# A change to a kernel

A Trainium2 kernel in raw Bass. Each change is traced through the code before it is run; then its result is given, and at the end why.

## The inputs

From the reference program:

~~~python
kernel_name = 'mk_sandwich_d1_jaxref_r4_1c79d3'
~~~

The reference program's inputs, by name, type and shape:

~~~text
L0_attn_hidden_states: float32 [4, 1024, 256]
L0_attn_Wq: float32 [256, 256]
L0_attn_Wk: float32 [256, 256]
L0_attn_fc1_w: float32 [16, 1]
L0_attn_fc1_b: float32 [16]
L0_attn_fc2_w: float32 [256, 16]
L0_attn_fc2_b: float32 [256]
L0_ffn_gate_w: float32 [256, 8]
L0_ffn_gate_b: float32 [8]
L0_ffn_w1: float32 [8, 256, 1024]
L0_ffn_b1: float32 [8, 1024]
L0_ffn_w2: float32 [8, 1024, 256]
L0_ffn_b2: float32 [8, 256]
~~~

## The kernel

This version passes the check below. Parts that the changes do not touch are left out, as marked.

~~~python
from contextlib import ExitStack
import numpy as np
import concourse.bass as bass
from concourse import mybir
F32 = mybir.dt.float32
F32R = mybir.dt.float32r
BF16 = mybir.dt.bfloat16
I32 = mybir.dt.int32
U32 = mybir.dt.uint32
ALU = mybir.AluOpType
ACT = mybir.ActivationFunctionType
AX_X = mybir.AxisListType.X
P = 128
EPS = 1e-5
RSQRT_MAGIC = float(0x5F3759DF)
MASKED = -1e30
B, L, D = 4, 1024, 256
NT = B * L
KC = D // P
TB = L // P
TT = NT // P
INNER = 16
HK = INNER + 1
HID = 64
NE, F = 8, 1024
FC = F // P
TM = 256
TPE = NT // TM
MAXG = 2 * NT // TM + NE
AHEAD = 2
SG = 4
SPLITS = 4
WQ = FC * D // SPLITS
STEPS = TT // SG
DONE_STEPS = (B - 1) * TB // SG
REGION = NT + TM
XW = D + 4
ONE = 1
NP = NE + 2
C_END, C_TILES, C_ROW = 0, NE, NE + NP
ID_AT, NEXT_AT = 11, 14
WORD_MAX = (1 << 17) - 1
TAB = 64 + TPE
C_ALL = C_ROW + TAB
BATCH_SENT = 2 * TB * 16
SP_ENDS = 4
END_SENT = NE * 16
SEND_FIRST = (6, 8, 11)
RSQRT_LINKS = 10
LN1_LINKS = 1 + RSQRT_LINKS
ROPE_LINKS = 3
HID_LINKS = 3
MID_LINKS = RSQRT_LINKS + 1 + 1 + RSQRT_LINKS
FIRST = 6
ROUTE_LINKS = 11
def hold(eng, sem, value, passed):
    eng.wait_ge(sem, value)
    eng.sem_inc(passed, 1)
class Chain:
    def __init__(self, eng, sem, done, links, passed=None):
        self.eng, self.sem, self.done, self.links, self.n, self.passed = eng, sem, done, links, 0, passed
    def __call__(self, ins, own=False):
        self.n += 1
        ins.then_inc(self.sem, 1)
        self.eng.wait_ge(self.sem, self.done * self.links + self.n)
        if own:
            self.eng.sem_inc(self.passed, 1)
    def end(self):
        assert self.n == self.links, (self.n, self.links)
def rsqrt(ch, out, var, work):
    dve = ch.eng
    v, y, t = work
    ch(dve.tensor_scalar(v, var, EPS, None, ALU.add))
    ch(dve.tensor_scalar(y.bitcast(I32), v.bitcast(I32), -0.5, RSQRT_MAGIC, ALU.mult, ALU.add))
    ch(dve.tensor_tensor(t, y, y, ALU.mult))
    ch(dve.tensor_tensor(t, t, v, ALU.mult))
    ch(dve.tensor_scalar(out, t, 0.375, -1.25, ALU.mult, ALU.add))
    ch(dve.tensor_tensor(t, t, out, ALU.mult))
    ch(dve.scalar_tensor_tensor(out=y, in0=t, scalar=1.875, in1=y, op0=ALU.add, op1=ALU.mult))
    ch(dve.tensor_tensor(t, y, y, ALU.mult))
    ch(dve.scalar_tensor_tensor(out=t, in0=t, scalar=-0.5, in1=v, op0=ALU.mult, op1=ALU.mult))
    ch(dve.scalar_tensor_tensor(out=out, in0=t, scalar=1.5, in1=y, op0=ALU.add, op1=ALU.mult))
def build(nc, x_in, wqT, wkT, fc1_w, fc1_b, fc2_wT, fc2_b, low_rows, gate_w, gate_b, w1, b1T, w2, b2,
          cos_t, sin_t, ident_c, mask_c, tri_c, out):
    x_rows = x_in.rearrange("b l d -> (b l) d")
    out_rows = out.rearrange("b l d -> (b l) d")
    sorted_x = nc.dram_tensor("sorted_x", [NE * REGION, XW], F32).ap()
    sum_y = nc.dram_tensor("sum_y", [NT + TM, D], F32).ap()
    with ExitStack() as ctx:
        def sb(name, shape, dt, c=ctx):
            return c.enter_context(nc.sbuf_tensor(name, shape, dt))
        def sem(name, c=ctx):
            return c.enter_context(nc.semaphore(name))
        x_all = sb("x_all", [P, TT, D], F32)
        ident = sb("ident", [P, P], F32)
        b2_all = sb("b2_all", [P, NE, D], F32)
        b1_all = sb("b1_all", [P, NE, FC], F32)
        b1_now = [sb(f"b1_now{i}", [P, FC], F32) for i in range(2)]
        iota_e = sb("iota_e", [P, NE], F32)
        steer = sb("steer", [1, C_ALL], I32)
        w_stage = [sb(f"w_stage{i}", [P, 2, FC * D], F32) for i in range(2)]
        with ExitStack() as wctx:
            w_hi0 = sb("w_hi0", [P, 2, FC * D], F32R, wctx)
            w_lo0 = sb("w_lo0", [P, 2, FC * D], F32R, wctx)
        z = [sb(f"z{s}", [P, SG, D], F32) for s in range(STEPS)]
        weights_in = [[sem(f"w{i + 1}_in{par}") for i in range(2)] for par in range(2)]
        w_hi_ready = [sem("w1_hi_ready"), sem("w2_hi_ready")]
        w_split = [sem("w1_split"), sem("w2_split")]
        xt = sb("xt", [P, TM // P, XW], F32)
        xrow = sb("xrow", [P, TB, XW], F32)
        fill = sb("fill", [P, TM // P, XW], F32)
        slot_i = sb("slot_i", [P, 2 * TB], I32)
        fwarm = sb("fwarm", [P, 16], F32)
        rows_sent = sem("rows_sent")
        tile_in = sem("tile_in")
        b1_taken = sem("b1_taken")
        passed = sem("passed")
        def load_first(sp, e, par):
            sp.dma_start(w_stage[par][:, 0, :].rearrange("p (k f) -> p k f", k=KC),
                         w1[bass.ds(e, 1), :, :].rearrange("e (k p) f -> p (e k) f", p=P)
                         ).then_inc(weights_in[par][0], 16)
        def load_second(sp, e, par):
            sp.dma_start(w_stage[par][:, 1, :].rearrange("p (c d) -> p c d", c=FC),
                         w2[bass.ds(e, 1), :, :].rearrange("e (c p) d -> p (e c) d", p=P)
                         ).then_inc(weights_in[par][1], 16)
        def send_rows(pool, which, rows):
            for i in which:
                pool.indirect_dma_start(
                    out=sorted_x, out_offset=bass.IndirectOffsetOnAxis(ap=slot_i[:, i:i + 1], axis=0),
                    in_=rows[:, i % TB, :], in_offset=None).then_inc(rows_sent, 16)
        def high_piece(act, e, par, i, q):
            act.activation(w_hi[par][:, i, q * WQ:(q + 1) * WQ], w_stage[par][:, i, q * WQ:(q + 1) * WQ],
                           ACT.Copy).then_inc(w_hi_ready[i], 1)
        def low_piece(dve, e, par, i, q):
            piece = slice(q * WQ, (q + 1) * WQ)
            dve.wait_ge(w_hi_ready[i], e * SPLITS + q + 1)
            low = dve.tensor_tensor(w_lo[par][:, i, piece], w_stage[par][:, i, piece],
                                    w_hi[par][:, i, piece].bitcast(F32), ALU.subtract)
            if q == SPLITS - 1:
                low.then_inc(w_split[i], 1)
        def take_b1(act, place, e, par):
            if type(place) is not int or place > 0:
                act.wait_ge(b1_taken, place)
            act.activation(b1_now[par][:], b1_all[:, bass.ds(e, 1), :].rearrange("p e c -> p (e c)"),
                           ACT.Copy).then_inc(b1_taken, 1)
        block = ctx.enter_context(nc.Block())
        with ExitStack() as actx:
            def sa(name, shape, dt):
                return sb(name, shape, dt, actx)
            def pa(name, shape, dt):
                return actx.enter_context(nc.psum_tensor(name, shape, dt))
            xn = sa("xn", [P, TB, D], F32)
            xT_hi = sa("xT_hi", [P, KC, L], F32R)
            xT_lo = sa("xT_lo", [P, KC, L], F32R)
            qk = sa("qk", [P, 2, KC, L], BF16)
            with ExitStack() as rctx:
                rope_a = sb("rope_a", [P, 2, L], BF16, rctx)
                rope_b = sb("rope_b", [P, 2, L], BF16, rctx)
                qkr = sb("qkr", [P, 2, KC, L], BF16, rctx)
            xrow_last = sa("xrow_last", [P, TB, XW], F32)
            sa("pad_roped", [P, 4 * L - TB * XW], F32)
            wqk_hi = sa("wqk_hi", [P, KC, 2, D], F32R)
            wqk_lo = sa("wqk_lo", [P, KC, 2, D], F32R)
            cos_sb = sa("cos_sb", [P, L], BF16)
            sin_sb = sa("sin_sb", [P, L], BF16)
            identb = sa("identb", [P, P], BF16)
            mask = sa("mask", [P, P], BF16)
            tri = sa("tri", [P, P], BF16)
            ones = sa("ones", [P, P], BF16)
            fc1w = sa("fc1w", [P, INNER], F32)
            fc1b = sa("fc1b", [P, INNER], F32)
            fc2 = sa("fc2", [P, D], F32)
            fc2_stats = sa("fc2_stats", [P, 6], F32)
            fc2_mv = sa("fc2_mv", [P, 2], F32)
            fc2c = sa("fc2c", [P, D], F32)
            fc2_hi = sa("fc2_hi", [P, D], F32R)
            fc2_parts = sa("fc2_parts", [P, D], F32R)
            lowrow = sa("lowrow", [P, 1], F32)
            gatew = sa("gatew", [P, KC, NE], F32)
            gateb = sa("gateb", [NE, 1], F32)
            ids_i = sa("ids_i", [P, TT], I32)
            ids = sa("ids", [P, TT], F32)
            place = sa("place", [P, 1], F32)
            iota_i = sa("iota_i", [P, NE], I32)
            fill_i = sa("fill_i", [P, TM // P], I32)
            stats = sa("stats", [P, TB, 6], F32)
            mv = sa("mv", [P, TB, 2], F32)
            rstd = sa("rstd", [P, TB], F32)
            shift = sa("shift", [P, TB], F32)
            nwork = sa("nwork", [P, 3, TB], F32)
            probs = sa("probs", [P, L], BF16)
            osum = sa("osum", [P, TB], F32)
            hid16 = sa("hid16", [P, TB, INNER], F32)
            hid = sa("hid", [P, TB, HID], F32)
            hidT = sa("hidT", [P, TB // 2, P], F32R)
            mstats = sa("mstats", [P, TB, 6], F32)
            mmv = sa("mmv", [P, TB, 2], F32)
            mrstd = sa("mrstd", [P, 2, TB], F32)
            mshift = sa("mshift", [P, TB], F32)
            mwork = sa("mwork", [P, 3, TB], F32)
            x3T = sa("x3T", [P, KC, L], F32)
            wqk = x3T[:].rearrange("p k n -> p (k n)")[:, 0:KC * 2 * D].rearrange("p (k i d) -> p k i d", k=KC, i=2)
            logitsT = sa("logitsT", [NE, 2, 512], F32)
            top8 = sa("top8", [P, TB, 8], F32)
            idx8 = sa("idx8", [P, TB, 8], U32)
            idxf = sa("idxf", [P, 2, TB], F32)
            onehot = sa("onehot", [P, 2, TB, NE], F32)
            chosen = sa("chosen", [P, TB, NE], BF16)
            scan_in = sa("scan_in", [P, NE, TB + 1], F32)
            scan_keep = sa("scan_keep", [P, NE, TB + 1], F32)
            carry = sa("carry", [P, NE, TB + 1], F32)
            pos = sa("pos", [P, TB, NE], F32)
            slot_w = sa("slot_w", [P, 2, TB, NE], F32)
            slot = sa("slot", [P, 2 * TB], F32)
            gdiff = sa("gdiff", [P, TB], F32)
            gexp = sa("gexp", [P, TB], F32)
            gden = sa("gden", [P, TB], F32)
            cnt = sa("cnt", [P, 6, NP], F32)
            cnt_i = sa("cnt_i", [P, 2, NP], I32)
            gm = sa("gm", [P, 4, NP], F32)
            gcol = sa("gcol", [P, 4], F32)
            gword = sa("gword", [P, 1], F32)
            ends = sa("ends", [P, NP], F32)
            done = sa("done", [P, NP], F32)
            regions = sa("regions", [P, NE], F32)
            row0 = sa("row0", [P, NP], F32)
            row_from = sa("row_from", [P, NP], F32)
            order = sa("order", [P, NP + 1], F32)
            picks = sa("picks", [P, NP], F32)
            perm = sa("perm", [P, NP, NE], F32)
            picked = sa("picked", [P, NP, NE], F32)
            id_word = sa("id_word", [P, NP], F32)
            cut_i = sa("cut_i", [P, 2], I32)
            held = sa("held", [P, NE], F32)
            most = sa("most", [P, 8], F32)
            busy_i = sa("busy_i", [P, 8], U32)
            pT = pa("pT", [P, 2, 512], F32)
            pP = pa("pP", [P, 2, 512], F32)
            pS = pa("pS", [P, 4, 512], F32)
            pA = pS[:, :, :].rearrange("p b (u d) -> p (b u) d", d=D)
            pLogT = pP[0:NE]
            pLog = pT[:, 0, 0:TB * NE]
            pWord = pP[0:1, 0, 0:P]
            pRank = pP[:, 1, 0:TB * NE]
            pTot = pP[:, 1, TB * NE:2 * TB * NE]
        with ExitStack() as ectx:
            def se(name, shape, dt):
                return sb(name, shape, dt, ectx)
            def pe_sum(name, shape, dt):
                return ectx.enter_context(nc.psum_tensor(name, shape, dt))
# ... lines 251 to 261 left out
            dest = se("dest", [P, TM // P], I32)
            y_mean = se("y_mean", [P, TM // P], F32)
            weight_ahead = se("weight_ahead", [P, TM // P], F32)
            dest_ahead = se("dest_ahead", [P, TM // P], I32)
            se("pad_weights1", [P, 2 * D - 72 + TB * XW], F32)
            y_ahead = se("y_ahead", [P, TM // P, D], F32)
            fsum = se("fsum", [P, TT], F32)
            frstd = se("frstd", [P, TT], F32)
            fwork = se("fwork", [P, 3, TT], F32)
            se("pad_rows_ahead", [P, 12 * D - TB * XW - 2 * D - 5 * TT + 432], F32)
            w_hi1 = se("w_hi1", [P, 2, FC * D], F32R)
            w_lo1 = se("w_lo1", [P, 2, FC * D], F32R)
            pL = pe_sum("pL", [P, 4, 512], F32)
            pX = pe_sum("pX", [P, KC, TM], F32)
            pY = pe_sum("pY", [P, 2, 512], F32)
        w_hi, w_lo = (w_hi0, w_hi1), (w_lo0, w_lo1)
        x_first = [sem("x_first0"), sem("x_first1")]
        x_second = sem("x_second")
        x_rest = sem("x_rest")
        ident_in = sem("ident_in")
        wqk_in = sem("wqk_in")
        consts_in = sem("consts_in")
        b2_in = sem("b2_in")
        tables_in = sem("tables_in")
        pool_set = sem("pool_set")
        set_up = sem("set_up")
        x_measured = sem("x_measured")
        ln1_link = sem("ln1_link")
        xn_stats = sem("xn_stats")
        xn_ready = sem("xn_ready")
        xn_turned = sem("xn_turned")
        xT_hi_ready = sem("xT_hi_ready")
        xT_ready = sem("xT_ready")
        projected = sem("projected")
        qk_ready = sem("qk_ready")
        rope_link = sem("rope_link")
        roped = sem("roped")
        scored = sem("scored")
        summed = sem("summed")
        mid_link = sem("mid_link")
        hid_link = sem("hid_link")
        fc2_link = sem("fc2_link")
        attn_measured = sem("attn_measured")
        attn_aggregated = sem("attn_aggregated")
        hid_ready = sem("hid_ready")
        hid_turned = sem("hid_turned")
        hidT_ready = sem("hidT_ready")
        mlp_done = sem("mlp_done")
        attn_added = sem("attn_added")
        x3_stats = sem("x3_stats")
        x3_ready = sem("x3_ready")
        x3_turned = sem("x3_turned")
        x3T_ready = sem("x3T_ready")
        logitsT_done = sem("logitsT_done")
        logitsT_ready = sem("logitsT_ready")
        logits_done = sem("logits_done")
        route_link = sem("route_link")
        gdiff_ready = sem("gdiff_ready")
        gexp_ready = sem("gexp_ready")
        chosen_ready = sem("chosen_ready")
        ranked = sem("ranked")
        ranks_read = sem("ranks_read")
        rows_ready = sem("rows_ready")
        rows_left = sem("rows_left")
        steer_link = sem("steer_link")
        steer_ready = sem("steer_ready")
        ends_ready = sem("ends_ready")
        words_ready = sem("words_ready")
        words_turned = sem("words_turned")
        ends_filled = sem("ends_filled")
        sums_cleared = sem("sums_cleared")
        tile_turned = sem("tile_turned")
        tag_saved = sem("tag_saved")
        xeT_hi_ready = sem("xeT_hi_ready")
        xeT_ready = sem("xeT_ready")
        l1_done = sem("l1_done")
        h_ready = sem("h_ready")
        h_hi_ready = sem("h_hi_ready")
        h_split = sem("h_split")
        l2_done = sem("l2_done")
        tag_link = sem("tag_link")
        y_added = sem("y_added")
        y_ready = sem("y_ready")
        y_meant = sem("y_meant")
        y_sent = sem("y_sent")
        y_left = sem("y_left")
        busy_link = sem("busy_link")
        busiest_known = sem("busiest_known")
        order_link = sem("order_link")
        plan_link = sem("plan_link")
        CONSTS = 6 + 12
        TAG_LINKS = 2
        pXa = [pT[:, i, :].rearrange("p (k n) -> p k n", k=KC) for i in (1, 0)]
        pYa = [pT[:, 1, :].rearrange("p (i d) -> p i d", d=D), pS[:, 1:3, 0:D]]
        weights_ahead = [weight_ahead, weight]
        dests_ahead = [dest_ahead, dest]
        ys_ahead = [y_ahead, y]
        def l1_bank(g, bk):
            return pP[:, 1 - bk % 2, :] if g == 0 else pS[:, bk, :]
        def turn_rows(pe, g):
            pe.wait_ge(tile_in, 16 * (g + 1))
            for k in range(KC):
                for i in range(TM // P):
                    mm = pe.transpose(pX[:, k, i * P:(i + 1) * P], xt[:, i, k * P:(k + 1) * P], ident[:])
            mm.then_inc(tile_turned, 1)
        def lower_rows(dve, g, turned):
            dve.wait_ge(xeT_hi_ready, g + 1)
            dve.tensor_tensor(xeT_lo[:], turned, xeT_hi[:].bitcast(F32), ALU.subtract).then_inc(xeT_ready, 1)
        def save_tag(dve, g):
            dve.wait_ge(tile_in, 16 * (g + 1))
            dve.tensor_copy(tag[:], xt[:, :, D:XW]).then_inc(tag_saved, 1)
        def busiest(eng):
            return eng.value_load(busy_i[0:1, 0:1].bitcast(I32), min_val=0, max_val=NE - 1)
        def fill_ends(eng, experts):
            for e in experts:
                end = eng.value_load(steer[0:1, C_END + e:C_END + e + 1], min_val=e * REGION,
                                     max_val=e * REGION + NT)
                eng.dma_start(sorted_x[bass.ds(end, TM), :].rearrange("(p a) c -> p a c", p=P),
                              fill[:]).then_inc(ends_filled, 16)
        @block.sync
        def _(sp):
            for h in range(2):
                sp.dma_start(x_all[:, h * TB // 2:(h + 1) * TB // 2, :],
                             x_rows[h * L // 2:(h + 1) * L // 2, :].rearrange("(t p) d -> p t d", p=P)
                             ).then_inc(x_first[h], 16)
            sp.dma_start(ident[:], ident_c).then_inc(ident_in, 16)
            for i, w in enumerate((wqT, wkT)):
                sp.dma_start(wqk[:, :, i, :], w.rearrange("(k p) d -> p k d", p=P)).then_inc(wqk_in, 16)
            sp.dma_start(x_all[:, TB:2 * TB, :], x_rows[L:2 * L, :].rearrange("(t p) d -> p t d", p=P)
                         ).then_inc(x_second, 16)
            for dst, src in ((fc1w[:], fc1_w.rearrange("i o -> o i").to_broadcast([P, INNER])),
                             (fc1b[:], fc1_b.rearrange("(o i) -> o i", o=1).to_broadcast([P, INNER])),
                             (gatew[:], gate_w.rearrange("(k p) e -> p k e", p=P)),
                             (gateb[:], gate_b.rearrange("(e o) -> e o", o=1)),
                             (lowrow[:], low_rows),
                             (b1_all[:], b1T)):
                sp.dma_start(dst, src).then_inc(consts_in, 16)
            for j in range(2):
                for i in range(3):
                    at = HID * j + HK * i
                    sp.dma_start(fc2[at:at + INNER, :], fc2_wT).then_inc(consts_in, 16)
                    sp.dma_start(fc2[at + INNER:at + HK, :],
                                 fc2_b.rearrange("(o d) -> o d", o=1)).then_inc(consts_in, 16)
            for b in range(2, B):
                sp.dma_start(x_all[:, b * TB:(b + 1) * TB, :],
                             x_rows[b * L:(b + 1) * L, :].rearrange("(t p) d -> p t d", p=P)).then_inc(x_rest, 16)
            sp.dma_start(b2_all[:].rearrange("p e d -> p (e d)"),
                         b2.rearrange("e d -> (e d)").rearrange("(o n) -> o n", o=1).to_broadcast([P, NE * D])
                         ).then_inc(b2_in, 16)
            sp.wait_ge(pool_set, 8)
            sp.dma_start(sum_y.rearrange("(t p) d -> p t d", p=P),
                         fill[:, 0:1, 0:D].to_broadcast([P, TT + TM // P, D])
                         ).then_inc(sums_cleared, 16)
            sp.sem_inc(ends_filled, ONE)
            sp.wait_ge(busiest_known, 1)
            e0 = busiest(sp)
            load_first(sp, e0, 0)
            load_second(sp, e0, 0)
            e1 = sp.value_load(busy_i[0:1, 2:3].bitcast(I32), min_val=0, max_val=NE - 1)
            load_first(sp, e1, 1)
            load_second(sp, e1, 1)
            sp.wait_ge(rows_sent, AHEAD * BATCH_SENT)
            for g in range(AHEAD):
                if g > 0:
                    sp.wait_ge(tile_turned, g)
                    sp.wait_ge(tag_saved, g)
                sp.dma_start(xt[:], sorted_x[bass.ds(e0 * REGION + g * TM, TM), :].rearrange("(a p) c -> p a c", p=P)
                             ).then_inc(tile_in, 16)
            sp.wait_ge(ends_ready, 1)
            fill_ends(sp, range(SP_ENDS))
        def scatter_rows(pool, i, rows, to):
            pool.indirect_dma_start(
                out=sum_y, out_offset=bass.IndirectOffsetOnAxis(ap=to[:, i:i + 1], axis=0),
                in_=rows[:, i, :], in_offset=None,
                compute_op=ALU.add).then_inc(y_sent, 16)
        @block.gpsimd
        def _(pool):
            def scatter_ahead(pool, g):
                for i in range(TM // P):
                    pool.wait_ge(y_ready, 2 * g + i + 1)
                    scatter_rows(pool, i, ys_ahead[g], dests_ahead[g])
            pool.sem_inc(rows_left, ONE)
            for dst, src in ((cos_sb, cos_t), (sin_sb, sin_t), (mask, mask_c), (tri, tri_c)):
                pool.dma_start(dst[:], src).then_inc(tables_in, 16)
            pool.memset(ones[:], 1.0).then_inc(pool_set, 1)
            pool.memset(hid[:], 0.0).then_inc(pool_set, 1)
            pool.memset(fill[:], 0.0).then_inc(pool_set, 1)
            pool.iota(ids_i[:], pattern=[[1, TT]], base=0, channel_multiplier=TT).then_inc(pool_set, 1)
            pool.iota(iota_i[:], pattern=[[1, NE]], base=0, channel_multiplier=0).then_inc(pool_set, 1)
            pool.iota(fill_i[:], pattern=[[1, TM // P]], base=NT, channel_multiplier=TM // P).then_inc(pool_set, 1)
            pool.wait_ge(pool_set, 6)
            pool.tensor_copy(fill[:, :, D], fill_i[:]).then_inc(pool_set, 1)
            pool.memset(fill[:, :, D + 1:D + 2], -1.0).then_inc(pool_set, 1)
            with pool.Fori(0, B - 1) as b:
                hold(pool, rows_ready, b + 1, passed)
                send_rows(pool, range(2 * TB), xrow)
                hold(pool, rows_sent, (b + 1) * BATCH_SENT, rows_left)
            pool.sem_inc(y_left, ONE)
            pool.wait_ge(sums_cleared, 16)
            pool.wait_ge(rows_ready, B)
            send_rows(pool, range(SEND_FIRST[0]), xrow_last)
            scatter_ahead(pool, 0)
            send_rows(pool, range(SEND_FIRST[0], SEND_FIRST[1]), xrow_last)
            hold(pool, y_sent, 32, y_left)
            scatter_ahead(pool, 1)
            send_rows(pool, range(SEND_FIRST[1], SEND_FIRST[2]), xrow_last)
            hold(pool, y_sent, 64, y_left)
            send_rows(pool, range(SEND_FIRST[2], 2 * TB), xrow_last)
        @block.scalar
        def _(act):
            act.sem_inc(gexp_ready, ONE)
            def norm_x(b):
                act.wait_ge(xn_stats, b + 1)
                act.wait_ge(xn_turned, b * 4)
                for t in range(TB):
                    act.activation(xn[:, t, :], x_all[:, b * TB + t, :], ACT.Identity, bias=shift[:, t:t + 1],
                                   scale=rstd[:, t:t + 1]).then_inc(xn_ready, 1)
            def turn_hi(b):
                act.wait_ge(projected, b * 8)
                for n in range(2 * KC):
                    h, k = n // KC, n % KC
                    act.wait_ge(xn_turned, b * 4 + n + 1)
                    act.activation(xT_hi[:, k, h * 512:(h + 1) * 512], pT[:, n % 2, :],
                                   ACT.Copy).then_inc(xT_hi_ready, 1)
            def take_qk(b, roped_before, split_from=8):
                act.wait_ge(roped, 2 * roped_before)
                for n in range(8):
                    h, i, m = n // 4, (n // 2) % 2, n % 2
                    act.wait_ge(projected, b * 8 + n + 1)
                    act.activation(qk[:, i, m, h * 512:(h + 1) * 512], pP[:, n % 2, :],
                                   ACT.Copy).then_inc(qk_ready, 1)
                    if n >= split_from:
                        piece = n - split_from
                        if piece % SPLITS == 0:
                            act.wait_ge(weights_in[0][piece // SPLITS], 16)
                        high_piece(act, 0, 0, piece // SPLITS, piece % SPLITS)
            def sum_exps(b, tiles):
                act.wait_ge(hid_ready, b + ONE)
                for t in tiles:
                    act.wait_ge(scored, b * TB + t + 1)
                    act.wait_ge(summed, b * TB + t)
                    n = (t + 1) * P
                    act.activation(probs[:, 0:n],
                                   pS[:, 2 * (t % 2):2 * (t % 2) + 2, :].rearrange("p b n -> p (b n)")[:, 0:n],
                                   ACT.Exp, scale=1.0 / D ** 0.5,
                                   accum_out=osum[:, t:t + 1]).then_inc(summed, 1)
            def take_hid(c):
                act.wait_ge(hid_turned, c + 1 + ONE)
                act.activation(hidT[:].rearrange("p g n -> p (g n)"), pT[:, 0, :],
                               ACT.Copy).then_inc(hidT_ready, 1)
            def turn_hi_ahead(g):
                act.wait_ge(tile_turned, g + 1)
                act.activation(xeT_hi[:], pXa[g], ACT.Copy).then_inc(xeT_hi_ready, 1)
            def inner_ahead(g):
                if g > 0:
                    act.wait_ge(h_split, 4 * g + ONE)
                for bk in range(4):
                    act.wait_ge(l1_done, 4 * g + bk + 1)
                    for i in range(2):
                        c = 2 * bk + i
                        a = act.activation(h[:, c, :], l1_bank(g, bk)[:, i * TM:(i + 1) * TM], ACT.Gelu,
                                           bias=b1_now[0][:, c:c + 1])
                    a.then_inc(h_ready, 1)
            def norm_x3(c, ahead=False):
                act.wait_ge(x3_stats, c + 1)
                if not ahead:
                    act.wait_ge(rows_left, c + ONE)
                out = xrow_last if ahead else xrow
                def rows(h):
                    for t in range(4 * h, 4 * h + 4):
                        act.activation(out[:, t, 0:D], x_all[:, c * TB + t, :], ACT.Identity,
                                       bias=mshift[:, t:t + 1],
                                       scale=mrstd[:, 1, t:t + 1]).then_inc(x3_ready, 1)
                rows(0)
                if ahead:
                    rows(1)
                for h in range(2):
                    if h == 1 and not ahead:
                        rows(1)
                    for k in range(KC):
                        act.wait_ge(x3_turned, c * 4 + KC * h + k + 1)
                        act.activation(x3T[:, k, h * 512:(h + 1) * 512], pT[:, k, :],
                                       ACT.Copy).then_inc(x3T_ready, 1)
                act.wait_ge(logits_done, c)
                for h in range(2):
                    act.wait_ge(logitsT_done, c * 2 + h + 1)
                    act.activation(logitsT[:, h, :], pLogT[:, h, :], ACT.Identity,
                                   bias=gateb[:, 0:1]).then_inc(logitsT_ready, 1)
            def weigh(c):
                act.wait_ge(gdiff_ready, c + 1)
                act.activation(gexp[:], gdiff[:], ACT.Exp).then_inc(gexp_ready, 1)
            norm_x(0)
            turn_hi(0)
            take_qk(0, 0)
            act.wait_ge(consts_in, 16 * CONSTS)
            sum_exps(0, range(TB))
            def batch(j, split_from=8):
                take_hid(j)
                norm_x(j + 1)
                turn_hi(j + 1)
                take_qk(j + 1, j + 1, split_from)
                norm_x3(j)
                sum_exps(j + 1, range(FIRST))
                weigh(j)
                sum_exps(j + 1, range(FIRST, TB))
            with act.Fori(0, B - 2) as j:
                batch(j)
            batch(B - 2, 2)
            for piece in range(6, 2 * SPLITS):
                high_piece(act, 0, 0, piece // SPLITS, piece % SPLITS)
            turn_hi_ahead(0)
            take_hid(B - 1)
            act.activation(warm[:, 0:1], iota_e[:, 0:1], ACT.Gelu)
            act.wait_ge(busiest_known, 1)
            take_b1(act, 0, busiest(act), 0)
            act.wait_ge(b1_taken, 1)
            inner_ahead(0)
            turn_hi_ahead(1)
            norm_x3(B - 1, ahead=True)
            act.activation(warm[:, 1:2], iota_e[:, 0:1], ACT.Exp)
            weigh(B - 1)
            inner_ahead(1)
        @block.tensor
        def _(pe):
            pe.sem_inc(hid_turned, ONE)
            pe.sem_inc(l2_done, ONE)
            def turn_x(b):
                for n in range(2 * KC):
                    h, k = n // KC, n % KC
                    if n >= 2:
                        pe.wait_ge(xT_ready, b * 4 + n - 1)
                    for u in range(4):
                        t = 4 * h + u
                        if k == 0:
                            pe.wait_ge(xn_ready, b * TB + t + 1)
                        mm = pe.transpose(pT[:, n % 2, u * P:(u + 1) * P], xn[:, t, k * P:(k + 1) * P], ident[:])
                    mm.then_inc(xn_turned, 1)
            def project(b, routed):
                pe.wait_ge(ranks_read, routed + ONE)
                for n in range(8):
                    h, i, m = n // 4, (n // 2) % 2, n % 2
                    pe.wait_ge(xT_ready, b * 4 + 2 * (h + 1))
                    if n >= 2:
                        pe.wait_ge(qk_ready, b * 8 + n - 1)
                    tok = slice(h * 512, (h + 1) * 512)
                    mo = slice(m * P, (m + 1) * P)
                    for k in range(KC):
                        for w, x in ((wqk_lo, xT_hi), (wqk_hi, xT_hi), (wqk_hi, xT_lo)):
                            mm = pe.matmul(pP[:, n % 2, :], w[:, k, i, mo], x[:, k, tok],
                                           start=(k == 0 and w is wqk_lo), stop=(k == KC - 1 and x is xT_lo))
                    mm.then_inc(projected, 1)
            def score(b, tiles):
                pe.wait_ge(attn_added, b * TB)
                for t in tiles:
                    if t == tiles[0]:
                        pe.wait_ge(roped, 2 * b + (1 if tiles[-1] < TB // 2 else 2))
                    if t >= 2:
                        pe.wait_ge(summed, b * TB + t - 1)
                    keys = (t + 1) * P
                    for a in range(0, keys, 512):
                        n = min(512, keys - a)
                        bank = pS[:, 2 * (t % 2) + a // 512, :]
                        last = a + n == keys
                        for m in range(KC):
                            mm = pe.matmul(bank[:, 0:n], qkr[:, 0, m, t * P:(t + 1) * P],
                                           qkr[:, 1, m, a:a + n], start=(m == 0), stop=(m == KC - 1 and not last))
                        if last:
                            mm = pe.matmul(bank[:, n - P:n], identb[:], mask[:], start=False, stop=True)
                    mm.then_inc(scored, 1)
            def attention_mlp(c):
                pe.wait_ge(hid_ready, c + 1 + ONE)
                for g in range(TB // 2):
                    mm = pe.transpose(pT[:, 0, g * P:(g + 1) * P],
                                      hid[:, 2 * g:2 * g + 2, :].rearrange("p t h -> p (t h)"), ident[:])
                mm.then_inc(hid_turned, 1)
                pe.wait_ge(hidT_ready, c + 1)
                pe.wait_ge(summed, (c + 1) * TB)
                for g in range(TB // 2):
                    for j in range(2):
                        rows = slice(HID * j, HID * j + 3 * HK)
                        mm = pe.matmul(pA[:, 4 * j + g, :], hidT[rows, g, :], fc2_parts[rows, :],
                                       start=True, stop=True)
                    if g % 2 == 1:
                        mm.then_inc(mlp_done, 1)
            def turn_ahead(g):
                pe.wait_ge(tile_in, 16 * (g + 1))
                for k in range(KC):
                    for i in range(TM // P):
                        mm = pe.transpose(pXa[g][:, k, i * P:(i + 1) * P], xt[:, i, k * P:(k + 1) * P], ident[:])
                mm.then_inc(tile_turned, 1)
            def first_layer_ahead(g, banks):
# ... lines 653 to 665 left out
            def second_chunk(g, c, i):
                rows = slice(i * P, (i + 1) * P)
                for s, w in ((h_lo, w_hi0), (h_hi, w_hi0), (h_hi, w_lo0)):
                    mm = pe.matmul(pYa[g][:, i, :], s[:, c, rows], w[:, 1, c * D:(c + 1) * D],
                                   start=(c == 0 and s is h_lo), stop=(c == FC - 1 and w is w_lo0))
                if c == FC - 1:
                    mm.then_inc(l2_done, 1)
            def second_layer_rows(i):
                pe.wait_ge(w_split[1], 1)
                pe.wait_ge(h_split, 4 + ONE)
                for c in range(FC):
                    second_chunk(0, c, i)
            def second_layer_ahead(chunks):
                pe.wait_ge(h_ready, 4 + 3)
                for c in chunks:
                    if c % 2 == 0:
                        pe.wait_ge(h_split, 4 + c // 2 + 1 + ONE)
                    for i in range(TM // P):
                        second_chunk(1, c, i)
            def turn_x3(c, h, rows):
                for k in range(KC):
                    if h == 1:
                        pe.wait_ge(x3T_ready, c * 4 + k + 1)
                    for u in range(4):
                        t = 4 * h + u
                        if k == 0:
                            pe.wait_ge(x3_ready, c * TB + t + 1)
                        mm = pe.transpose(pT[:, k, u * P:(u + 1) * P], rows[:, t, k * P:(k + 1) * P], ident[:])
                    mm.then_inc(x3_turned, 1)
            def gate_half(c, h):
                for k in range(KC):
                    pe.wait_ge(x3T_ready, c * 4 + KC * h + k + 1)
                    mm = pe.matmul(pLogT[:, h, :], gatew[:, k, :], x3T[:, k, h * 512:(h + 1) * 512],
                                   start=(k == 0), stop=(k == KC - 1))
                mm.then_inc(logitsT_done, 1)
            def gate(c, fronts, ahead=False):
                turn_x3(c, 0, xrow_last if ahead else xrow)
                if ahead:
                    first_layer_ahead(1, range(2, 3))
                    turn_x3(c, 1, xrow_last)
                    gate_half(c, 0)
                else:
                    pe.wait_ge(qk_ready, fronts * 8)
                    gate_half(c, 0)
                    turn_x3(c, 1, xrow)
                gate_half(c, 1)
                for t in range(TB):
                    if t % 4 == 0:
                        hold(pe, logitsT_ready, c * 2 + t // 4 + 1, passed)
                    mm = pe.transpose(pLog[:, t * NE:(t + 1) * NE], logitsT[:, t // 4, t % 4 * P:(t % 4 + 1) * P],
                                      ident[0:NE, 0:NE])
                mm.then_inc(logits_done, 1)
            def rank(c):
                pe.wait_ge(chosen_ready, c + 1)
                ch = chosen[:].rearrange("p t e -> p (t e)")
                pe.matmul(pRank, tri[:], ch, start=True, stop=True)
                pe.matmul(pTot, ones[:], ch, start=True, stop=True).then_inc(ranked, 1)
# ... lines 723 to 757 left out
        def _(dve):
# ... lines 759 to 762 left out
            def measure_x(b, tiles=range(TB)):
                for t in tiles:
                    s = dve.bn_stats(stats[:, t, :], x_all[:, b * TB + t, :])
                if tiles[-1] == TB - 1:
                    s.then_inc(x_measured, 1)
            def scale_x(b):
                hold(dve, x_measured, b + 1, passed)
                ch = Chain(dve, ln1_link, b, LN1_LINKS, passed)
                for t in range(TB):
                    s = dve.bn_aggr(mv[:, t, :], stats[:, t, :])
                ch(s)
                dve.wait_ge(xn_ready, b * TB)
                rsqrt(ch, rstd[:], mv[:, :, 1], [nwork[:, i, :] for i in range(3)])
                dve.scalar_tensor_tensor(out=shift[:], in0=mv[:, :, 0], scalar=-1.0, in1=rstd[:],
                                         op0=ALU.mult, op1=ALU.mult).then_inc(xn_stats, 1)
                ch.end()
            def turn_lo(b, pieces=range(2 * KC)):
                for n in pieces:
                    h, k = n // KC, n % KC
                    dve.wait_ge(xT_hi_ready, b * 4 + n + 1)
                    tok = slice(h * 512, (h + 1) * 512)
                    dve.tensor_tensor(xT_lo[:, k, tok], pT[:, n % 2, :], xT_hi[:, k, tok].bitcast(F32),
                                      ALU.subtract).then_inc(xT_ready, 1)
# ... lines 786 to 816 left out
            def stats_attn(c):
                for g in range(TB // 2):
                    if g % 2 == 0:
                        dve.wait_ge(mlp_done, c * (TB // 4) + g // 2 + 1)
                    for j in range(2):
                        s = dve.bn_stats(mstats[:, 2 * g + j, :], pA[:, 4 * j + g, :])
                s.then_inc(attn_measured, 1)
            def aggregate():
                for t in range(TB):
                    s = dve.bn_aggr(mmv[:, t, :], mstats[:, t, :])
                return s
            def aggregate_attn(c):
                hold(dve, attn_measured, c + 1, passed)
                aggregate().then_inc(attn_aggregated, 1)
            def split_bank(g, bk):
                cs = slice(2 * bk, 2 * bk + 2)
                dve.wait_ge(h_ready, 4 * g + bk + 1)
                dve.tensor_copy(h_hi[:, cs, :], h[:, cs, :]).then_inc(h_hi_ready, 1)
                dve.wait_ge(h_hi_ready, 4 * g + bk + 1)
                dve.tensor_tensor(h_lo[:, cs, :], h[:, cs, :], h_hi[:, cs, :].bitcast(F32),
                                  ALU.subtract).then_inc(h_split, 1)
            def weigh_rows_ahead(g, e0):
                dve.wait_ge(tag_saved, g + 1)
                ch = Chain(dve, tag_link, g, TAG_LINKS)
                me = iota_e[:, bass.ds(e0, 1)]
                dve.tensor_copy(dests_ahead[g][:], tag[:, :, 0])
                dve.scalar_tensor_tensor(out=wa[:], in0=tag[:, :, 1], scalar=me, in1=tag[:, :, 2],
                                         op0=ALU.is_equal, op1=ALU.mult)
                ch(dve.scalar_tensor_tensor(out=wb[:], in0=tag[:, :, 1], scalar=me, in1=tag[:, :, 3],
                                            op0=ALU.not_equal, op1=ALU.mult))
                ch(dve.tensor_tensor(weights_ahead[g][:], wa[:], wb[:], ALU.add))
                ch.end()
# ... lines 849 to 861 left out
            def find_busiest():
                dve.tensor_tensor(held[:], carry[:, :, TB], regions[:], ALU.subtract).then_inc(busy_link, 1)
                dve.wait_ge(busy_link, 1)
                dve.max(most[:], held[:]).then_inc(busy_link, 1)
                dve.wait_ge(busy_link, 2)
                dve.max_index(busy_i[:], most[:], held[:]).then_inc(busiest_known, 1)
            def mid(c, ahead=False):
                work = [mwork[:, i, :] for i in range(3)]
                ch = Chain(dve, mid_link, c, MID_LINKS, passed)
                dve.wait_ge(attn_aggregated, c + 1)
                rsqrt(ch, mrstd[:, 0, :], mmv[:, :, 1], work)
                for t in range(TB):
                    xt = x_all[:, c * TB + t, :]
                    s = dve.scalar_tensor_tensor(out=xt, in0=pA[:, 4 * (t % 2) + t // 2, :],
                                                 scalar=mrstd[:, 0, t:t + 1], in1=xt,
                                                 op0=ALU.mult, op1=ALU.add).then_inc(attn_added, 1)
                hold(dve, attn_added, (c + 1) * TB, passed)
                for t in range(TB):
                    s = dve.bn_stats(mstats[:, t, :], x_all[:, c * TB + t, :])
# ... lines 881 to 889 left out
                ch.end()
            def route(c, rows=xrow):
                ch = Chain(dve, route_link, c, ROUTE_LINKS, passed)
                hold(dve, logits_done, c + 1, passed)
                for t in range(TB):
                    s = dve.max(top8[:, t, :], pLog[:, t * NE:(t + 1) * NE])
# ... lines 896 to 933 left out
            def order_experts():
                dve.tensor_copy(order[:, 0:1], busy_i[:, 0:1])
                dve.tensor_copy(order[:, 1:NE - 1].rearrange("p (a b) -> p a b", b=2),
                                busy_i[:, 2:NE].rearrange("p (b a) -> p a b", b=2))
                dve.tensor_copy(order[:, NE - 1:NP + 1],
                                busy_i[:, 1:2].to_broadcast([P, 4])).then_inc(order_link, 1)
            def plan_order():
                n = [0]
                def ch(ins):
                    n[0] += 1
                    ins.then_inc(plan_link, 1)
                    dve.wait_ge(plan_link, n[0])
# ... lines 946 to 970 left out
                def ch(ins):
                    n[0] += 1
                    ins.then_inc(steer_link, 1)
                    dve.wait_ge(steer_link, n[0])
# ... lines 975 to 1056 left out
            def split_ahead(pieces):
                for piece in pieces:
                    if piece % SPLITS == 0:
                        dve.wait_ge(weights_in[0][piece // SPLITS], 16)
                    low_piece(dve, 0, 0, piece // SPLITS, piece % SPLITS)
# ... lines 1062 to 1112 left out
        def load_sums(sp, s):
            sp.dma_start(y_sum[s], y_tiles[:, s * SG:(s + 1) * SG, :]).then_inc(sum_in[s], 16)
        def is_last(e):
            return type(e) is int and e == NE - 1
        def over_tiles(eng, start, first, none, tile, roomy=False, between=None, halving=False):
            def rest(e, who, par, n, base):
                if roomy:
# ... lines 1120 to 1149 left out
            def expert(pair, par, part=0):
# ... lines 1151 to 1171 left out
                with eng.If(n >= 1):
                    first(e, who, then, pair, par, base)
                    with eng.If(n >= 2):
                        rest(e, who, par, n, base)
# ... lines 1176 to 1194 left out
        def _(sp):
            def tile_word(sp, g):
                return sp.value_load(steer[0:1, bass.ds(C_ROW + g, 1)], min_val=0,
                                     max_val=2 * (NE * REGION - TM) - 1)
            def load_tile(sp, word):
                hold(sp, rows_sent, (word & 1) * BATCH_SENT + (B - 1) * BATCH_SENT, passed)
                hold(sp, ends_filled, (word & 1) * END_SENT + ONE, passed)
                sp.dma_start(xt[:], sorted_x[bass.ds(word >> 1, TM), :].rearrange("(a p) c -> p a c", p=P)
                             ).then_inc(tile_in, 16)
            def start(e, pair, par, base):
                if type(e) is not int:
                    word = sp.value_load(steer[0:1, bass.ds(C_TILES + 2 + e, 1)], min_val=0, max_val=WORD_MAX)
                    who = (word >> ID_AT) & 7
                    hold(sp, w_split[0], e + 1, passed)
                    load_first(sp, who, par)
                    hold(sp, w_split[1], e + 1, passed)
                    load_second(sp, who, par)
            def tile(e, who, par, g):
                word = tile_word(sp, g + 2 - AHEAD)
                hold(sp, tile_turned, g + 2, passed)
                hold(sp, tag_saved, g + 2, passed)
                load_tile(sp, word)
            sp.wait_ge(steer_ready, 2)
# ... lines 1218 to 1228 left out
            def between(base):
                hold(sp, y_left, base + ONE, passed)
                for i in range(2):
                    sp.wait_ge(w_split[i], NE)
                for s in range(DONE_STEPS):
                    load_sums(sp, s)
            def first(e, who, then, pair, par, g):
                tile(e, who, par, g)
            over_tiles(sp, start, first, None, tile, between=between)
            hold(sp, y_left, total + ONE, passed)
            hold(sp, tile_in, total * 16 + 32, passed)
            for s in range(DONE_STEPS, STEPS):
                load_sums(sp, s)
        @block.gpsimd
        def _(pool):
            pool.wait_ge(steer_ready, 2)
            def tile(e, who, par, g):
                for i in range(TM // P):
                    hold(pool, y_ready, 2 * g + i + 1, passed)
                    scatter_rows(pool, i, y, dest)
                hold(pool, y_sent, (g + 1) * 32, y_left)
            def first(e, who, then, pair, par, g):
                tile(e, who, par, g)
            over_tiles(pool, None, first, None, tile)
        @block.scalar
        def _(act):
            def turn_hi(g):
                act.wait_ge(tile_turned, g + 1)
                act.activation(xeT_hi[:], pX[:], ACT.Copy).then_inc(xeT_hi_ready, 1)
            def take_bank(par, g, bk):
                act.wait_ge(l1_done, 4 * g + bk + 1)
                for i in range(2):
                    c = 2 * bk + i
                    a = act.activation(h[:, c, :], pL[:, bk, i * TM:(i + 1) * TM], ACT.Gelu,
                                       bias=b1_now[par][:, c:c + 1])
                a.then_inc(h_ready, 1)
                if bk == 0:
                    act.wait_ge(l2_done, 2 * g + ONE)
                act.wait_ge(h_ready, 4 * g + bk + 1)
                act.activation(h_hi[:, 2 * bk:2 * bk + 2, :], h[:, 2 * bk:2 * bk + 2, :],
                               ACT.Copy).then_inc(h_hi_ready, 1)
            def tile(e, who, par, g):
                act.wait_ge(b1_taken, e + 1)
                act.wait_ge(h_split, 4 * g + ONE)
                for bk in range(4):
                    take_bank(par, g, bk)
                turn_hi(g + 1)
            def first(e, who, then, pair, par, g):
                act.activation(warm[:, bass.ds(e, 1)], iota_e[:, 0:1], ACT.Gelu)
                if not is_last(e):
# ... lines 1279 to 1294 left out
            def none(e, then, pair, par, base):
                if not is_last(e):
                    act.wait_ge(l2_done, 2 * base + ONE)
                    for i in range(2):
                        act.wait_ge(weights_in[1 - par][i], (pair + par + 1) * 16)
                        for q in range(SPLITS):
                            high_piece(act, e + 1, 1 - par, i, q)
                    take_b1(act, e + 1, then, 1 - par)
            act.wait_ge(steer_ready, 2)
            turn_hi(AHEAD)
            over_tiles(act, None, first, none, tile, halving=True)
        @block.tensor
        def _(pe):
            def start(e, pair, par, base):
                hold(pe, w_split[0], e + 1, passed)
            def tile(e, who, par, g):
                hi, lo = w_hi[par], w_lo[par]
# ... lines 1312 to 1324 left out
                for c in range(FC):
                    if c % 2 == 0:
                        pe.wait_ge(h_split, 4 * g + c // 2 + 1 + ONE)
                    for i in range(TM // P):
# ... lines 1329 to 1332 left out
                        if c == FC - 1:
                            mm.then_inc(l2_done, 1)
            def first(e, who, then, pair, par, g):
                tile(e, who, par, g)
            pe.wait_ge(steer_ready, 2)
            pe.wait_ge(y_added, 2 + ONE)
            over_tiles(pe, start, first, None, tile, roomy=True)
        @block.vector
        def _(dve):
            def split_bank(g, bk):
                cs = slice(2 * bk, 2 * bk + 2)
                dve.wait_ge(h_hi_ready, 4 * g + bk + 1)
                dve.tensor_tensor(h_lo[:, cs, :], h[:, cs, :], h_hi[:, cs, :].bitcast(F32),
                                  ALU.subtract).then_inc(h_split, 1)
            def weigh_rows(who, g):
                dve.wait_ge(y_left, g + ONE)
                dve.wait_ge(tag_saved, g + 1)
                ch = Chain(dve, tag_link, g, TAG_LINKS)
                me = iota_e[:, bass.ds(who, 1)]
                dve.tensor_copy(dest[:], tag[:, :, 0])
                dve.scalar_tensor_tensor(out=wa[:], in0=tag[:, :, 1], scalar=me, in1=tag[:, :, 2],
                                         op0=ALU.is_equal, op1=ALU.mult)
                ch(dve.scalar_tensor_tensor(out=wb[:], in0=tag[:, :, 1], scalar=me, in1=tag[:, :, 3],
                                            op0=ALU.not_equal, op1=ALU.mult))
                ch(dve.tensor_tensor(weight[:], wa[:], wb[:], ALU.add))
                ch.end()
# ... lines 1359 to 1370 left out
            def tile(e, who, par, g):
                dve.wait_ge(l2_done, 2 * g + ONE)
                for bk in range(4):
                    split_bank(g, bk)
                lower_rows(dve, g + 1, pX[:])
                weigh_rows(who, g)
                save_tag(dve, g + 1)
                for i in range(TM // P):
                    take_rows(who, g, i)
            def first(e, who, then, pair, par, g):
                dve.wait_ge(l2_done, 2 * g + ONE)
                if not is_last(e):
# ... lines 1383 to 1401 left out
            def none(e, then, pair, par, base):
                if not is_last(e):
                    for i in range(2):
                        dve.wait_ge(weights_in[1 - par][i], (pair + par + 1) * 16)
                        for q in range(SPLITS):
                            low_piece(dve, e + 1, 1 - par, i, q)
            dve.wait_ge(steer_ready, 2)
            over_tiles(dve, None, first, none, tile, halving=True)
        with ExitStack() as octx:
            def sm(name):
                return sem(name, octx)
# ... lines 1413 to 1416 left out
            OUT_LINKS = 1 + RSQRT_LINKS
            out_tiles = out_rows.rearrange("(t p) d -> p t d", p=P)
            GROUPS = ((0, 3), (3, 6), (6, 8))
            @block.sync
            def _(sp):
                for s in range(STEPS):
                    sp.wait_ge(out_ready, s + 1)
                    sp.dma_start(out_tiles[:, s * SG:(s + 1) * SG, :], z[s][:]).then_inc(stored, 16)
                sp.wait_ge(stored, 16 * STEPS)
            @block.vector
            def _(dve):
                def root(v):
                    s0, s1 = GROUPS[v]
                    part = slice(s0 * SG, s1 * SG)
                    ch = Chain(dve, out_link, v, OUT_LINKS)
                    dve.wait_ge(act_squared, s1 * SG)
                    ch(dve.tensor_scalar(fsum[:, part], fsum[:, part], 1.0 / D, None, ALU.mult))
                    rsqrt(ch, frstd[:, part], fsum[:, part], [fwork[:, i, part] for i in range(3)])
                    ch.end()
                def apply(v):
                    for s in range(*GROUPS[v]):
                        for u in range(SG):
                            t = s * SG + u
                            last = dve.scalar_tensor_tensor(out=z[s][:, u, :], in0=y_sum[s][:, u, :],
                                                            scalar=frstd[:, t:t + 1], in1=x_all[:, t, :],
                                                            op0=ALU.mult, op1=ALU.add)
                        last.then_inc(out_ready, 1)
# ... lines 1444 to 1447 left out
            def _(act):
                for t in range(TT):
                    if t % SG == 0:
                        act.wait_ge(sum_in[t // SG], 16)
                    act.activation(z[t // SG][:, t % SG, :], y_sum[t // SG][:, t % SG, :], ACT.Square,
                                   accum_out=fsum[:, t:t + 1]).then_inc(act_squared, 1)
def low_rows():
    at = np.arange(P) % HID // HK
    return np.where(at == 2, np.float32(-1.0), np.float32(0.0))[:, None]
def constants():
    inv = np.float32(32.0) ** (-np.arange(0, D, 2, dtype=np.float32) / np.float32(D))
    ang = np.arange(L, dtype=np.float32)[None, :] * inv.astype(np.float32)[:, None]
    row, col = np.arange(P)[:, None], np.arange(P)[None, :]
    return {
        "cos_t": np.cos(ang),
        "sin_t": np.sin(ang),
        "ident_c": (row == col).astype(np.float32),
        "mask_c": np.where(col > row, np.float32(MASKED), np.float32(0.0)),
        "tri_c": (row < col).astype(np.float32),
    }
def kernel(**inputs):
# ... lines 1469 to 1490 left out
    args = [nc.dram_tensor(k, v.shape, mybir.dt.from_np(v.dtype), kind="ExternalInput").ap() for k, v in arrays.items()]
    args.append(nc.dram_tensor("out", [B, L, D], F32, kind="ExternalOutput").ap())
# ... lines 1493 to 1496 left out
~~~

## The check

Each version is built for the chip and then run in the instruction-level simulator with its race detector on. The run must end, and the outputs must be finite and agree with the reference within bounds. A version can fail by a data race, a semaphore race, a deadlock, NaN or inf, wrong values, a read of memory that it has not written, or a refusal by the build. The simulator fills memory that was never written with NaN and refuses most reads of bytes that still belong to an earlier tile.

## Change 1, to the kernel above

~~~diff
--- before.py
+++ after.py
@@ -46,6 +46,7 @@
 SP_ENDS = 4
 END_SENT = NE * 16
 SEND_FIRST = (6, 8, 11)
+IN_FLIGHT = 2
 RSQRT_LINKS = 10
 LN1_LINKS = 1 + RSQRT_LINKS
 ROPE_LINKS = 3
@@ -454,7 +455,10 @@
             pool.memset(fill[:, :, D + 1:D + 2], -1.0).then_inc(pool_set, 1)
             with pool.Fori(0, B - 1) as b:
                 hold(pool, rows_ready, b + 1, passed)
-                send_rows(pool, range(2 * TB), xrow)
+                for i in range(2 * TB):
+                    if i >= IN_FLIGHT:
+                        hold(pool, rows_sent, b * BATCH_SENT + (i - IN_FLIGHT + 1) * 16, passed)
+                    send_rows(pool, (i,), xrow)
                 hold(pool, rows_sent, (b + 1) * BATCH_SENT, rows_left)
             pool.sem_inc(y_left, ONE)
             pool.wait_ge(sums_cleared, 16)
~~~

### Trace

1. Inventory, in diff order.
   - Hunk 1 adds the constant `IN_FLIGHT = 2`.
   - Hunk 2, in the gpsimd loop over batches 0 to 2, replaces one `send_rows(pool, range(2 * TB), xrow)` by sixteen single calls. Calls with i from 2 to 15 are preceded by `hold(pool, rows_sent, b * BATCH_SENT + (i - IN_FLIGHT + 1) * 16, passed)`. It touches `rows_sent` (wait), `passed` (increment), `xrow`, `slot_i` and `sorted_x`. No buffer or shape is new.

2. Are the same rows still sent? `send_rows` takes `for i in which`, and `(i,)` is a valid one-element tuple. It reads `slot_i[:, i:i + 1]` and `rows[:, i % TB, :]`. For i = 0, 7, 8, 15 the row tiles are 0, 7, 0, 7, as before. Sixteen transfers add 16 each, so a batch adds 256, and `BATCH_SENT = 2 * 8 * 16 = 256`. The data and the total are unchanged.

3. Can a new threshold be unreachable?
   - b=0, i=2 waits for 16 with two transfers issued (32 to come).
   - b=0, i=3 waits for 32 with three issued (48).
   - b=1, i=8 waits for 256 + 112 = 368 with eight issued (256 + 128 = 384).
   - b=2, i=15 waits for 512 + 224 = 736 with fifteen issued (752).

   Each threshold lies below what has been issued, so no deadlock arises. The closing hold then asks for 256, 512, 768, which all sixteen transfers meet.

4. Does the extra `passed` traffic disturb a waiter? `hold` increments it after its wait; no printed line waits on `passed`, only `hold` and `Chain` increment it. The count grows by 14 per batch. No printed threshold depends on it.

5. Which increments can meet the new wait? At b=0, i=2, transfers 0 and 1 have both been issued on the Pool queue with nothing between them, and both carry `.then_inc(rows_sent, 16)`. The wait value 16 is meant as "transfer 0 is complete". The Trainium skill, in DMA: Bandwidth & Descriptors, says that a software-generated DMA posts one +1 from each of 16 engines, each when its own share lands, and that two DMAs in flight sharing one semaphore can fill each other's count. Eight increments from transfer 0 and eight from transfer 1 therefore also give 16. The same queue does not restore the order either, since completion is not ordered across the engines.

6. Does a later trip escape this? At i=3, value 32, transfers 0, 1 and 2 are issued, 48 increments possible. The hold for i=2 guaranteed only a count of 16, so even transfer 0 need not be whole. At b=1, i=2, value 272: the hold at 256 closed batch 0 exactly, but transfers 0 and 1 of batch 1 are again both open. At b=2, i=15, value 736, transfer 14 can supply part of the count owed to earlier ones. All 14 new waits in each of three batches have this form, because `IN_FLIGHT` is 2 rather than 1.

7. Do the earlier waits on the semaphore have that form? `hold(pool, rows_sent, (b + 1) * BATCH_SENT, rows_left)` asks for the full sum of everything issued. The next batch is issued only after it. SP's `wait_ge(rows_sent, AHEAD * BATCH_SENT)` asks for 512, and batch 2 starts only behind the hold for 512. SP's later hold for 768 or 1024 likewise falls on a total closed before more is issued, or on the final total. Elsewhere concurrent loads have their own counters: `x_first[h]`, `weights_in[par][i]`, `sum_in[s]`. So the partial wait is new to this kernel's protocol.

8. Does memory also become unsafe? `xrow` is rewritten by `norm_x3` only after `rows_left`, which the full-count hold increments; the last batch uses `xrow_last`. The reads of `sorted_x` stay behind the 512 count or a later closed one. The new waits guard no memory, so an early pass produces no stale data and no wrong value. That does not close step 5: the fault lies in the wait itself.

9. Omitted lines: the ones in `route` that write `slot_i` are not printed; the send order and `rows_ready` gate are unchanged, so they do not decide this.

10. Weighing. Counts are reachable, totals match and buffers stay protected. The one fault is a wait below the total of two or more outstanding transfers that increment the same semaphore. It is met at b=0, i=2, before any expert tile is processed, and the race detector would be expected to report it there as a semaphore race.

Verdict before the run: it fails with a semaphore race (chance of passing: 8 in 100).

### Result

The version failed with a semaphore race.

~~~text
SemaphoreRace: Pool (I-223) waits for semaphore $108 rows_sent >= 16, which can be met by Pool (I-214) (incremented it to 16) and also by Pool (I-217) (incremented it to 32): on hardware the wait may pass after either.
~~~

## Trying a fix

Step 5 found it: Pool's I-223 is the i = 2 hold for `rows_sent >= 16`, with I-214 and I-217, transfers 0 and 1, both outstanding. A repair must wait only for totals of everything issued. Waiting after each pair does so and leaves SP's 512, 768 and 1024 intact.

~~~diff
--- before.py
+++ after.py
@@ -457,6 +457,6 @@
                 hold(pool, rows_ready, b + 1, passed)
                 for i in range(2 * TB):
-                    if i >= IN_FLIGHT:
-                        hold(pool, rows_sent, b * BATCH_SENT + (i - IN_FLIGHT + 1) * 16, passed)
+                    if i > 0 and i % IN_FLIGHT == 0:
+                        hold(pool, rows_sent, b * BATCH_SENT + i * 16, passed)
                     send_rows(pool, (i,), xrow)
                 hold(pool, rows_sent, (b + 1) * BATCH_SENT, rows_left)
~~~

Before transfer i = 2, 4, up to 14, exactly i transfers of the batch have been issued, so the hold for `b * BATCH_SENT + i * 16` needs every increment: 32, 64, up to 224 in batch 0. The closing hold for 256 still covers the last pair. At most two transfers are outstanding. All totals stay the same and are reachable. The remaining risk is a second fault hidden by the first, which seems small because buffers and other waits are unchanged. Chance of passing: 94 in 100.

The patched version passed the check.

The run confirms that waits on closed totals satisfy the detector; the patched version was not run on a chip. The patch cures the fault and keeps the limit of two in flight, but gives up the sliding window: transfer 2 now waits for transfer 1 too. "A repair must wait only for totals of everything issued" is too strong: one semaphore per in-flight slot would also do, with SP's and the closing waits adapted.

## Why change 1 failed

The Trainium skill's DMA page gives the ground: two DMAs in flight sharing one semaphore can fill each other's count. The rule that follows: unless an earlier wait closed exactly that total before more was issued, only the full count of all transfers in flight on a semaphore shows that a given one has landed. The original loop kept to it with one wait per batch at 256, 512 or 768. The early pass is real on a chip, but `rows_left` and the 512 count guard `xrow` and `sorted_x`, so only the pacing would loosen (not run).

The trace in hindsight. The forecast was right, and step 5 decided it. The recounts in step 3 (368 against 384, 736 against 752) hold.

Step 7 has a false side remark: "Elsewhere concurrent loads have their own counters". `consts_in` is shared by 18 transfers, `wqk_in` by two, and `y_sent` by two scatters per tile. The printed waits for `16 * CONSTS` and for 32 and 64 on `y_sent` are safe because they equal all that has been issued, not because the counters are separate. The wait on `wqk_in` is not printed.

The failing run settles that the checker objects at the first such wait, and the patched version shows that totals of 32, 64 and so on up to 224 within batch 0 are accepted. Neither run tests step 8, no harm to data. Step 9 noted left-out lines without resting on them.

To carry over. When a change adds a wait between DMAs that share one semaphore, compare the waited value with everything already issued on it; a smaller value identifies no particular transfer, even when all of them come from one queue, unless an earlier wait closed exactly that total before more was issued.
